# Edge-attribute loads on the sync queue: split into two separately issued parts and paced against the scatter-adds

A Trainium2 kernel in raw Bass, reviewed for correctness before it was run.

## The reference

~~~python
import numpy as np
import jax
import jax.numpy as jnp
def _softmax(x, axis=-1):
    return jax.nn.softmax(x, axis=axis)
def _gelu(x):
    return jax.nn.gelu(x, approximate=True)
def _silu(x):
    return jax.nn.silu(x)
def _sigmoid(x):
    return jax.nn.sigmoid(x)
def _layernorm(x, axis=-1, eps=1e-05):
    m = jnp.mean(x, axis=axis, keepdims=True)
    v = jnp.var(x, axis=axis, keepdims=True)
    return (x - m) / jnp.sqrt(v + eps)
def _scatter_add(tgt, idx, src, axis=0):
    return tgt.at[idx].add(src)
def _segment_sum(src, seg, n):
    return jax.ops.segment_sum(src, seg, n)
kernel_name = 'mk_gnn_resnorm_d1_gnn_r32_399ebe'
def setup_inputs(seed: int=0):
    np.random.seed(seed)
    _w = jnp.asarray
    def _rec_inputs():
        import jax
        import jax.numpy as jnp
        _gk = jax.random.key(seed)
        x = -1.686e-05 + 1 * jax.random.normal(jax.random.fold_in(_gk, 1), (50000, 160), jnp.float32)
        src = jax.random.randint(jax.random.fold_in(_gk, 2), (50000,), 0, 50000, jnp.int32)
        dst = jnp.minimum((50000 * jax.random.uniform(jax.random.fold_in(_gk, 3), (50000,)) ** 2.0).astype(jnp.int32), 49999)
        _o = jnp.argsort(dst, stable=True)
        src = src[_o]
        dst = dst[_o]
        edge_attr_32 = 0.000196303 + 1.00016 * jax.random.normal(jax.random.fold_in(_gk, 11), (50000, 32), jnp.float32)
        node_vec1 = -0.00915711 + 0.999674 * jax.random.normal(jax.random.fold_in(_gk, 13), (50000, 1), jnp.float32)
        return (x, src, dst, edge_attr_32, node_vec1)
    x, src, dst, edge_attr_32, node_vec1 = _rec_inputs()
    def _L0_gnn_setup():
        import jax, jax.numpy as jnp
        import numpy as np
        MUL0_N, MUL1_N = (64, 32)
        MUL0_E, MUL1_E = (8, 8)
        MUL0_H, MUL1_H = (64, 32)
        N_NODES, N_EDGES = (50000, 25000)
        D_NODE = MUL0_N + 3 * MUL1_N
        D_EDGE = MUL0_E + 3 * MUL1_E
        D_HID = MUL0_H + 3 * MUL1_H
        def _split(x, mul0, mul1):
            s = x[..., :mul0]
            v = x[..., mul0:].reshape(x.shape[0], mul1, 3)
            return (s, v)
        def fctp_messages(x, e, W1, W2, W3, W4):
            xs, xv = _split(x, MUL0_N, MUL1_N)
            es, ev = _split(e, MUL0_E, MUL1_E)
            inv_sqrt2 = 1.0 / np.sqrt(2.0)
            s1 = jnp.einsum('ea,eb,abc->ec', xs, es, W1) * (1.0 / np.sqrt(MUL0_N * MUL0_E))
            s2 = jnp.einsum('eai,ebi,abc->ec', xv, ev, W2) * (1.0 / (np.sqrt(3.0) * np.sqrt(MUL1_N * MUL1_E)))
            out_s = (s1 + s2) * inv_sqrt2
            v1 = jnp.einsum('ea,ebi,abc->eci', xs, ev, W3) * (1.0 / np.sqrt(MUL0_N * MUL1_E))
            v2 = jnp.einsum('eai,eb,abc->eci', xv, es, W4) * (1.0 / np.sqrt(MUL1_N * MUL0_E))
            out_v = (v1 + v2) * inv_sqrt2
            return jnp.concatenate([out_s, out_v.reshape(out_v.shape[0], -1)], axis=-1)
        key = jax.random.key(seed)
        ks = jax.random.split(key, 12)
        node_features = jax.random.normal(ks[0], (N_NODES, D_NODE), dtype=jnp.float32)
        edge_index = jax.random.randint(ks[1], (2, N_EDGES), 0, N_NODES, dtype=jnp.int64)
        edge_attr_tensor = jax.random.normal(ks[2], (N_EDGES, D_EDGE), dtype=jnp.float32)
        node_attr_scalar_raw = jax.random.normal(ks[3], (N_NODES, 1), dtype=jnp.float32)
        W1 = jax.random.normal(ks[4], (MUL0_N, MUL0_E, MUL0_H), dtype=jnp.float32)
        W2 = jax.random.normal(ks[5], (MUL1_N, MUL1_E, MUL0_H), dtype=jnp.float32)
        W3 = jax.random.normal(ks[6], (MUL0_N, MUL1_E, MUL1_H), dtype=jnp.float32)
        W4 = jax.random.normal(ks[7], (MUL1_N, MUL0_E, MUL1_H), dtype=jnp.float32)
        Wm = jax.random.normal(ks[8], (D_HID, D_HID), dtype=jnp.float32) / np.sqrt(D_HID)
        bm = jnp.zeros((D_HID,), dtype=jnp.float32)
        Wu = jax.random.normal(ks[9], (D_NODE + D_HID, D_NODE), dtype=jnp.float32) / np.sqrt(D_NODE + D_HID)
        bu = jnp.zeros((D_NODE,), dtype=jnp.float32)
        return {'node_features': node_features, 'edge_index': edge_index, 'edge_attr_tensor': edge_attr_tensor, 'node_attr_scalar_raw': node_attr_scalar_raw, 'W1': W1, 'W2': W2, 'W3': W3, 'W4': W4, 'Wm': Wm, 'bm': bm, 'Wu': Wu, 'bu': bu}
    _L0_gnn_all = _L0_gnn_setup()
    _L0_gnn_in = {k: v for k, v in _L0_gnn_all.items() if k in ('W1', 'W2', 'W3', 'W4', 'Wm', 'bm', 'Wu', 'bu')}
    del _L0_gnn_all
    return {'x': x, 'src': src, 'dst': dst, 'edge_attr_32': edge_attr_32, 'node_vec1': node_vec1, 'L0_gnn_W1': _L0_gnn_in['W1'], 'L0_gnn_W2': _L0_gnn_in['W2'], 'L0_gnn_W3': _L0_gnn_in['W3'], 'L0_gnn_W4': _L0_gnn_in['W4'], 'L0_gnn_Wm': _L0_gnn_in['Wm'], 'L0_gnn_bm': _L0_gnn_in['bm'], 'L0_gnn_Wu': _L0_gnn_in['Wu'], 'L0_gnn_bu': _L0_gnn_in['bu']}
def reference(x, src, dst, edge_attr_32, node_vec1, L0_gnn_W1, L0_gnn_W2, L0_gnn_W3, L0_gnn_W4, L0_gnn_Wm, L0_gnn_bm, L0_gnn_Wu, L0_gnn_bu):
    import jax
    import jax.numpy as jnp
    def _L0_gnn_ref(node_features, edge_index, edge_attr_tensor, node_attr_scalar_raw, W1, W2, W3, W4, Wm, bm, Wu, bu):
        import jax, jax.numpy as jnp
        import numpy as np
        MUL0_N, MUL1_N = (64, 32)
        MUL0_E, MUL1_E = (8, 8)
        MUL0_H, MUL1_H = (64, 32)
        N_NODES, N_EDGES = (50000, 25000)
        D_NODE = MUL0_N + 3 * MUL1_N
        D_EDGE = MUL0_E + 3 * MUL1_E
        D_HID = MUL0_H + 3 * MUL1_H
        def _split(x, mul0, mul1):
            s = x[..., :mul0]
            v = x[..., mul0:].reshape(x.shape[0], mul1, 3)
            return (s, v)
        def fctp_messages(x, e, W1, W2, W3, W4):
            xs, xv = _split(x, MUL0_N, MUL1_N)
            es, ev = _split(e, MUL0_E, MUL1_E)
            inv_sqrt2 = 1.0 / np.sqrt(2.0)
            s1 = jnp.einsum('ea,eb,abc->ec', xs, es, W1) * (1.0 / np.sqrt(MUL0_N * MUL0_E))
            s2 = jnp.einsum('eai,ebi,abc->ec', xv, ev, W2) * (1.0 / (np.sqrt(3.0) * np.sqrt(MUL1_N * MUL1_E)))
            out_s = (s1 + s2) * inv_sqrt2
            v1 = jnp.einsum('ea,ebi,abc->eci', xs, ev, W3) * (1.0 / np.sqrt(MUL0_N * MUL1_E))
            v2 = jnp.einsum('eai,eb,abc->eci', xv, es, W4) * (1.0 / np.sqrt(MUL1_N * MUL0_E))
            out_v = (v1 + v2) * inv_sqrt2
            return jnp.concatenate([out_s, out_v.reshape(out_v.shape[0], -1)], axis=-1)
        row, col = (edge_index[0], edge_index[1])
        tp = fctp_messages(node_features[col], edge_attr_tensor, W1, W2, W3, W4)
        messages = tp @ Wm + bm
        agg = jax.ops.segment_sum(messages, row, num_segments=N_NODES)
        upd = jnp.concatenate([node_features, agg], axis=-1) @ Wu + bu
        return node_features + upd
    edge_index = jnp.stack([src, dst])
    x = _layernorm(x + _L0_gnn_ref(x, edge_index, edge_attr_32, node_vec1, L0_gnn_W1, L0_gnn_W2, L0_gnn_W3, L0_gnn_W4, L0_gnn_Wm, L0_gnn_bm, L0_gnn_Wu, L0_gnn_bu), axis=-1)
    return x
_drawn_inputs = setup_inputs
def setup_inputs(seed=0):
    import zlib
    import numpy as np
    out = dict(_drawn_inputs(seed))
    spreads = {'L0_gnn_bm': (0.0, 0.1), 'L0_gnn_bu': (0.0, 0.1)}
    factors = {}
    for name, (base, spread) in spreads.items():
        noise = np.random.default_rng([zlib.crc32(name.encode()), seed]).standard_normal(out[name].shape)
        drawn = base * np.exp(spread * noise) if base else spread * noise
        out[name] = jnp.asarray(drawn.astype(out[name].dtype))
    for name, factor in factors.items():
        out[name] = (out[name] * factor).astype(out[name].dtype)
    return out
~~~

## The kernel before

This version passed the check below.

~~~python
import itertools
from contextlib import ExitStack
import concourse.bass as bass
from concourse import mybir
F32 = mybir.dt.float32
BF16 = mybir.dt.bfloat16
I32 = mybir.dt.int32
U32 = mybir.dt.uint32
ALU = mybir.AluOpType
ACT = mybir.ActivationFunctionType
P = 128
TILES = 4
M1 = 4
NODES_A = 8
GN = P * NODES_A
AHEAD = 16
AGG_BUFS = 3
Y_BUFS = 5
GE = P * TILES
D = 160
NS, NV, DE = 64, 32, 32
ET = 10
NPROD = 22
USES = 6
ROUNDS = 7
XW = 224
MW = D + 1
SET_ROWS = 8
EPS = 1e-5
PACKED = {"ident": P, "eye4": NV, "sum": NV, "trash": TILES, "dup": 2, "w1": 4 * NS, "w2": 2 * NS, "w3": P,
          "w4": 2 * NV, "wux_a": D, "wux_b": D}
def shift(group, by, m=M1):
    j, u = group
    return j + (u + by) // m, (u + by) % m
def number(group, m=M1):
    return group[0] * m + group[1]
def at_least(group, least, m=M1):
    return not isinstance(group[0], int) or number(group, m) >= least
def run_slots(engine, slot, first, last, loop_from, loop_to, m=M1):
    assert loop_from % m == 0 and loop_to % m == 0
    for s in range(first, loop_from):
        slot((s // m, s % m))
    with engine.Fori(loop_from // m, loop_to // m) as j:
        for u in range(m):
            slot((j, u))
    for s in range(loop_to, last):
        slot((s // m, s % m))
def build(nc, x, x_rows, x_t, dst_idx, src_idx, src_row, e_rep, packed, packed_first, bu, out):
    n_nodes = x.shape[0]
    n_groups = dst_idx.shape[0]
    n_rows = (n_nodes + 2 * P + 1 + P - 1) // P * P
    full = n_nodes // GN
    rest = (n_nodes - full * GN) // NODES_A
    n_out = full + (rest > 0)
    assert rest * NODES_A + full * GN == n_nodes and n_out > AHEAD
    agg = nc.dram_tensor("agg", [n_rows, D], F32, kind="Internal").ap()
    with ExitStack() as ctx:
        def sb(name, shape, dt=F32):
            return ctx.enter_context(nc.sbuf_tensor(name, shape, dt))
        def two(name, shape, dt=F32):
            return [sb(f"{name}{u}", shape, dt) for u in range(2)]
        def four(name, shape, dt=F32):
            return [sb(f"{name}{u}", shape, dt) for u in range(M1)]
        def sem(name):
            return ctx.enter_context(nc.semaphore(name))
        packed_sb = sb("packed_sb", [P, sum(PACKED.values())])
        at = dict(zip(PACKED, itertools.accumulate([0, *PACKED.values()])))
        part = lambda name: packed_sb[:, at[name]:at[name] + PACKED[name]]
        ident_sb, eye4_sb, sum_sb = part("ident"), part("eye4"), part("sum")
        trash_sb, dup_sb = part("trash"), part("dup")
        w1_sb = part("w1").rearrange("p (t c) -> p t c", t=4)
        w2_sb = part("w2").rearrange("p (t c) -> p t c", t=2)
        w3_sb = part("w3")
        w4_sb = part("w4").rearrange("p (t c) -> p t c", t=2)
        wux_a, wux_b = part("wux_a"), part("wux_b")
        taken_bf = sb("taken_bf", [P, 1], BF16)
        wc_s = sb("wc_s", [P, D])
        wc_v = sb("wc_v", [97, D])
        start_rows = sb("start_rows", [P, SET_ROWS * D])
        dst_sb = four("dst_sb", [P, TILES], I32)
        src_sb = four("src_sb", [P, TILES], I32)
        row_sb = four("row_sb", [P, GE], I32)
        e_sb = two("e_sb", [P, ET, GE])
        xg = two("xg", [P, TILES, XW])
        spread = sb("spread", [P, TILES, 3 * P])
        A_sb = two("A_sb", [P, GE])
        prod = two("prod", [P, NPROD, GE])
        S_sb = two("S_sb", [P, GE])
        V_sb = two("V_sb", [97, GE])
        neg_src = two("neg_src", [P, TILES])
        apart = sb("apart", [P, TILES, 2 * P])
        same = two("same", [P, TILES, 2 * P])
        met = two("met", [P, 2, P], BF16)
        msg = two("msg", [P, TILES, MW])
        summed = four("summed", [P, 2, 2 * MW])
        moved = sb("moved", [P, TILES])
        row_idx = four("row_idx", [P, TILES], I32)
        stage = prod[0][:, :, :].rearrange("p n e -> p (n e)")
        wm_a, wm_b = stage[:, 0:225], stage[0:32, 225:450]
        wu2_a, wu2_b = stage[:, 450:610], stage[0:32, 610:770]
        nodes = prod[0][:, :, :].rearrange("p n e -> p (n e)")
        NB = GN * D // P
        an = [nodes[:, b * NB:(b + 1) * NB] for b in range(AGG_BUFS)]
        yn = [nodes[:, (AGG_BUFS + b) * NB:(AGG_BUFS + b + 1) * NB] for b in range(Y_BUFS)]
        homes = [prod[1][:, :, :], e_sb[0][:, :, :], e_sb[1][:, :, :]]
        xT = [home.rearrange("p n e -> p (n e)")[:, b * NB:(b + 1) * NB]
              for home, count in zip(homes, (8, 4, 4)) for b in range(count)]
        assert len(xT) == AHEAD
        stats = two("stats", [P, NODES_A, 6])
        mv = two("mv", [P, NODES_A, 2])
        eps_sb = sb("eps_sb", [P, 1])
        std = two("std", [P, NODES_A])
        rstd = two("rstd", [P, NODES_A])
        shift_n = two("shift_n", [P, NODES_A])
        ps = ctx.enter_context(nc.psum_tensor("ps", [P, 8, 512], F32))
        M_BANK, S_BANK, V_BANK, T_BANK = 0, 2, 3, 4
        msg_ps = ps[:, M_BANK:M_BANK + 2, 0:2 * MW]
        def t_bank(g, k):
            return T_BANK + (g[1] * USES + k) % 4
        consts_in = sem("consts_in")
        start_rows_in = sem("start_rows_in")
        start_rows_set = sem("start_rows_set")
        table_set = [sem(f"table_set{u}") for u in range(6)]
        dst_in = [sem(f"dst_in{u}") for u in range(M1)]
        src_in = [sem(f"src_in{u}") for u in range(M1)]
        es_in = [sem(f"es_in{u}") for u in range(M1)]
        ev_in = [sem(f"ev_in{u}") for u in range(M1)]
        x_gathered = [sem(f"x_gathered{u}") for u in range(M1)]
        scattered = sem("scattered")
        xT_in = [sem(f"xT_in{b}") for b in range(AHEAD)]
        agg_in = [sem(f"agg_in{b}") for b in range(AGG_BUFS)]
        nodes_out = [sem(f"nodes_out{b}") for b in range(Y_BUFS)]
        pool_passed = sem("pool_passed")
        sp_passed = sem("sp_passed")
        wc_ready = sem("wc_ready")
        t_ready = sem("t_ready")
        rounds = sem("rounds")
        msg_ready = sem("msg_ready")
        summed_ready = sem("summed_ready")
        upd_ready = sem("upd_ready")
        scaled = sem("scaled")
        x_spread = sem("x_spread")
        A_copied = sem("A_copied")
        S_copied = sem("S_copied")
        V_copied = sem("V_copied")
        negated = sem("negated")
        apart_done = sem("apart_done")
        same_done = sem("same_done")
        msg_copied = sem("msg_copied")
        summed_copied = sem("summed_copied")
        std_done = sem("std_done")
        normed = sem("normed")
        setup_done = sem("setup_done")
        wc_copied = sem("wc_copied")
        multiplied = sem("multiplied")
        parts_added = sem("parts_added")
        idx_step = sem("idx_step")
        added = sem("added")
        stats_done = sem("stats_done")
        mv_done = sem("mv_done")
        dve_passed = sem("dve_passed")
        rstd_step = sem("rstd_step")
        CONSTS = 2
        PIECES = (n_rows // P + SET_ROWS - 1) // SET_ROWS
        PIECES_OUT = 6
        DVE_SETUP = 9
        def hold(engine, passed):
            engine.sem_inc(passed, 1)
        block = ctx.enter_context(nc.Block())
        @block.sync
        def _(sp):
            def load_e(g):
                if at_least(g, 2):
                    sp.wait_ge(multiplied, number(g) * USES - 2 * USES + 4)
                sp.dma_start(e_sb[g[1] % 2][:, 0:4, :], e_rep[number(g), :, 0:4, :].unsqueeze(0).to_broadcast([32, 4, 4, GE])
                             ).then_inc(es_in[g[1]], 16)
                if at_least(g, 2):
                    sp.wait_ge(multiplied, number(g) * USES - 2 * USES + 6)
                sp.dma_start(e_sb[g[1] % 2][:, 4:ET, :], e_rep[number(g), :, 4:ET, :].unsqueeze(0).to_broadcast([32, 4, ET - 4, GE])
                             ).then_inc(ev_in[g[1]], 16)
            def load_dst(g):
                if at_least(g, 4):
                    sp.wait_ge(x_gathered[g[1]], g[0] * 64)
                sp.dma_start(dst_sb[g[1]][:, :], dst_idx[number(g), :, :]).then_inc(dst_in[g[1]], 16)
            def load_src(g):
                if at_least(g, 4):
                    sp.wait_ge(idx_step, number(g) * 2 - 6)
                    hold(sp, sp_passed)
                    sp.wait_ge(apart_done, number(g) - 3)
                sp.dma_start(src_sb[g[1]][:, :], src_idx[number(g), :, :]).then_inc(src_in[g[1]], 16)
                sp.dma_start(row_sb[g[1]][:, :], src_row[number(g), :, :].to_broadcast([P, GE])).then_inc(src_in[g[1]], 16)
            def start_table(k):
                if k >= PIECES_OUT:
                    sp.wait_ge(table_set[k % PIECES_OUT], 16 * (k // PIECES_OUT))
                cols = slice(k * SET_ROWS * D, min((k + 1) * SET_ROWS, n_rows // P) * D)
                sp.dma_start(agg.rearrange("(p r) d -> p (r d)", p=P)[:, cols],
                             start_rows[:, 0:cols.stop - cols.start]).then_inc(table_set[k % PIECES_OUT], 16)
            def slot(s):
                live = lambda d: not isinstance(s[0], int) or 0 <= number(s) + d < n_groups
                if live(4):
                    load_dst(shift(s, 4))
                if live(1):
                    load_src(shift(s, 1))
                if live(2):
                    load_e(shift(s, 2))
                if isinstance(s[0], int) and number(s) < 4:
                    for k in range(PIECES * (number(s) + 4) // 8, PIECES * (number(s) + 5) // 8):
                        start_table(k)
            sp.dma_start(start_rows[:, 0:D], bu.to_broadcast([P, D])).then_inc(start_rows_in, 16)
            for b in range(4):
                load_dst((0, b))
            load_e((0, 0))
            load_src((0, 0))
            sp.wait_ge(start_rows_set, 1)
            for k in range(PIECES // 8):
                start_table(k)
            load_e((0, 1))
            for k in range(PIECES // 8, PIECES // 2):
                start_table(k)
            run_slots(sp, slot, 0, n_groups, 8, (n_groups - 4) // M1 * M1)
            def load_xT(n):
                if n >= AHEAD:
                    sp.wait_ge(upd_ready, n - AHEAD + 1)
                sp.dma_start(xT[n % AHEAD], x_t[n, :, :]).then_inc(xT_in[n % AHEAD], 16)
            def load_agg(n):
                if n >= AGG_BUFS:
                    sp.wait_ge(added, n - AGG_BUFS + 1)
                parts = rest if n == full else P
                sp.dma_start(an[n % AGG_BUFS][0:parts, :],
                             agg[n * GN:n * GN + parts * NODES_A, :].rearrange("(p s) d -> p (s d)", s=NODES_A)
                             ).then_inc(agg_in[n % AGG_BUFS], 16)
            sp.wait_ge(rounds, ROUNDS * n_groups)
            for n in range(AHEAD):
                load_xT(n)
            sp.wait_ge(scattered, 16 * TILES * n_groups)
            def ahead(n):
                return min(AHEAD + (n_out - AHEAD) * n // (n_out - 4), n_out)
            for n in range(n_out):
                load_agg(n)
                for m in range(ahead(max(n - 1, 0)), ahead(n)):
                    load_xT(m)
        @block.gpsimd
        def _(pool):
            def gather(g, q):
                if q == 0:
                    pool.wait_ge(dst_in[g[1]], g[0] * 16 + 16)
                    if at_least(g, 2):
                        pool.wait_ge(t_ready, number(g) * USES - 2 * USES + 1)
                        pool.wait_ge(x_spread, number(g) - 1)
                    hold(pool, pool_passed)
                nc.gpsimd.indirect_dma_start(
                    xg[g[1] % 2][:, q, :], None, x_rows,
                    bass.IndirectOffsetOnAxis(dst_sb[g[1]][:, q:q + 1].bitcast(U32), 0)
                ).then_inc(x_gathered[g[1]], 16)
            def scatter(g, q):
                if q == 0:
                    pool.wait_ge(summed_copied, number(g) + 1)
                    pool.wait_ge(idx_step, number(g) * 2 + 2)
                if q % 2 == 0:
                    if at_least(g, 1) or q:
                        pool.wait_ge(scattered, number(g) * 64 + q * 16)
                    else:
                        for u in range(PIECES_OUT):
                            pool.wait_ge(table_set[u], 16 * ((PIECES - u + PIECES_OUT - 1) // PIECES_OUT))
                    hold(pool, pool_passed)
                nc.gpsimd.indirect_dma_start(
                    agg, bass.IndirectOffsetOnAxis(row_idx[g[1]][:, q:q + 1].bitcast(U32), 0),
                    summed[g[1]][:, q // 2, q % 2 * MW:q % 2 * MW + D], None, compute_op=ALU.add).then_inc(scattered, 16)
            def slot(s):
                live = lambda d: not isinstance(s[0], int) or 0 <= number(s) + d < n_groups
                for pair in range(2):
                    if live(2):
                        gather(shift(s, 2), 2 * pair)
                        gather(shift(s, 2), 2 * pair + 1)
                    if live(-3):
                        scatter(shift(s, -3), 2 * pair)
                        scatter(shift(s, -3), 2 * pair + 1)
            run_slots(pool, slot, -2, n_groups + 3, 8, (n_groups - 2) // M1 * M1)
            for n in range(n_out):
                parts = rest if n == full else P
                pool.wait_ge(normed, n + 1)
                hold(pool, pool_passed)
                pool.dma_start(out[n * GN:n * GN + parts * NODES_A, :].rearrange("(p s) d -> p (s d)", s=NODES_A),
                               yn[n % Y_BUFS][0:parts, :]).then_inc(nodes_out[n % Y_BUFS], 16)
            for b in range(Y_BUFS):
                pool.wait_ge(nodes_out[b], 16 * ((n_out - b + Y_BUFS - 1) // Y_BUFS))
        @block.scalar
        def _(act):
            act.dma_start(stage[:, 0:770], packed_first).then_inc(consts_in, 16)
            act.dma_start(packed_sb[:, :], packed).then_inc(consts_in, 16)
            act.wait_ge(consts_in, 16 * CONSTS)
            half = 0.5 ** 0.5
            nc.scalar.mul(w1_sb[:, :, :], w1_sb[:, :, :], half / (64 * 8) ** 0.5).then_inc(scaled, 1)
            nc.scalar.mul(w2_sb[:, :, :], w2_sb[:, :, :], half / (3 * 32 * 8) ** 0.5).then_inc(scaled, 1)
            nc.scalar.mul(w3_sb[:, :], w3_sb[:, :], half / (64 * 8) ** 0.5).then_inc(scaled, 1)
            nc.scalar.mul(w4_sb[:, :, :], w4_sb[:, :, :], half / (32 * 8) ** 0.5).then_inc(scaled, 1)
            def spread_x(g):
                act.wait_ge(x_gathered[g[1]], g[0] * 64 + 64)
                if at_least(g, 1):
                    act.wait_ge(t_ready, number(g) * USES - USES + 4)
                nc.scalar.activation(spread[:, :, :].rearrange("p q (c r) -> p q c r", r=4),
                                     xg[g[1] % 2][:, :, P:XW].unsqueeze(3).to_broadcast([P, TILES, 3 * NV, 4]),
                                     ACT.Copy).then_inc(x_spread, 1)
            def copy_A(g):
                act.wait_ge(t_ready, number(g) * USES + 1)
                nc.scalar.activation(A_sb[g[1] % 2][:, :], ps[:, t_bank(g, 0), :], ACT.Copy).then_inc(A_copied, 1)
            def copy_S(g):
                act.wait_ge(rounds, number(g) * ROUNDS + ROUNDS)
                if at_least(g, 2):
                    act.wait_ge(msg_ready, number(g) - 1)
                nc.scalar.activation(S_sb[g[1] % 2][:, :], ps[:, S_BANK, :], ACT.Copy).then_inc(S_copied, 1)
            def copy_V(g):
                act.wait_ge(rounds, number(g) * ROUNDS + ROUNDS)
                nc.scalar.activation(V_sb[g[1] % 2][0:96, :], ps[0:96, V_BANK, :], ACT.Copy).then_inc(V_copied, 1)
            def negate(g):
                act.wait_ge(src_in[g[1]], g[0] * 32 + 32)
                if at_least(g, 2):
                    act.wait_ge(apart_done, number(g) - 1)
                nc.scalar.activation(neg_src[g[1] % 2][:, :], src_sb[g[1]][:, :], ACT.Copy, scale=-1.0).then_inc(negated, 1)
            def find_apart(g):
                act.wait_ge(negated, number(g) + 1)
                if at_least(g, 1):
                    act.wait_ge(same_done, number(g) * 2)
                for q in range(TILES):
                    pair = row_sb[g[1]][:, q // 2 * 2 * P:q // 2 * 2 * P + 2 * P]
                    last = nc.scalar.activation(apart[:, q, :], pair, ACT.Abs, bias=neg_src[g[1] % 2][:, q:q + 1])
                last.then_inc(apart_done, 1)
            def find_same(g):
                act.wait_ge(apart_done, number(g) + 1)
                if at_least(g, 2):
                    act.wait_ge(summed_ready, number(g) - 1)
                nc.scalar.activation(same[g[1] % 2][:, :, :], apart[:, :, :], ACT.Relu, bias=1.0,
                                     scale=-1.0).then_inc(same_done, 1)
                nc.scalar.activation(met[g[1] % 2][:, :, :], apart[:, 0:TILES:2, P:2 * P], ACT.Relu, bias=1.0,
                                     scale=-1.0).then_inc(same_done, 1)
            def copy_msg(g):
                act.wait_ge(msg_ready, number(g) + 1)
                if at_least(g, 2):
                    act.wait_ge(summed_ready, number(g) - 1)
                nc.scalar.activation(msg[g[1] % 2][:, :, 0:D].rearrange("p (a b) d -> p a b d", a=2),
                                     msg_ps.rearrange("p a (b d) -> p a b d", b=2)[:, :, :, 0:D],
                                     ACT.Copy).then_inc(msg_copied, 1)
            def copy_summed(g):
                act.wait_ge(summed_ready, number(g) + 1)
                if at_least(g, 4):
                    act.wait_ge(scattered, number(g) * 64 - 192)
                nc.scalar.activation(summed[g[1]][:, :, :], msg_ps, ACT.Copy).then_inc(summed_copied, 1)
            def slot(s):
                live = lambda d: not isinstance(s[0], int) or 0 <= number(s) + d < n_groups
                if live(-2):
                    copy_S(shift(s, -2))
                    copy_V(shift(s, -2))
                    find_apart(shift(s, -2))
                if live(1):
                    spread_x(shift(s, 1))
                if live(-2):
                    find_same(shift(s, -2))
                    copy_msg(shift(s, -2))
                if live(-1):
                    negate(shift(s, -1))
                if live(1):
                    copy_A(shift(s, 1))
                if live(-2):
                    copy_summed(shift(s, -2))
            run_slots(act, slot, -1, n_groups + 2, 8, (n_groups - 1) // M1 * M1)
            def normalize(n):
                parts, y, v = rest if n == full else P, yn[n % Y_BUFS], n % 2
                act.wait_ge(rstd_step, n * 2 + 2)
                for q in range(NODES_A):
                    cols = slice(q * D, (q + 1) * D)
                    last = nc.scalar.activation(y[0:parts, cols], y[0:parts, cols], ACT.Identity,
                                                bias=shift_n[v][0:parts, q:q + 1], scale=rstd[v][0:parts, q:q + 1])
                last.then_inc(normed, 1)
            def root(n):
                parts, v = rest if n == full else P, n % 2
                act.wait_ge(mv_done, (n + 1) * NODES_A)
                if n >= 2:
                    act.wait_ge(rstd_step, n * 2 - 2)
                nc.scalar.activation(std[v][0:parts], mv[v][0:parts, :, 1], ACT.Sqrt,
                                     bias=eps_sb[0:parts, :]).then_inc(std_done, 1)
            for n in range(n_out):
                if n:
                    normalize(n - 1)
                root(n)
            normalize(n_out - 1)
        @block.vector
        def _(dve):
            nc.vector.memset(taken_bf[:, :], 2.0 ** 104).then_inc(setup_done, 1)
            dve.wait_ge(start_rows_in, 16)
            nc.vector.tensor_copy(start_rows[:, D:SET_ROWS * D].rearrange("p (r d) -> p r d", d=D),
                                  start_rows[:, 0:D].unsqueeze(1).to_broadcast([P, SET_ROWS - 1, D])
                                  ).then_inc(start_rows_set, 1)
            nc.vector.memset(eps_sb[:, :], EPS).then_inc(setup_done, 1)
            for u in range(2):
                nc.vector.memset(V_sb[u][96:97, :], 1.0).then_inc(setup_done, 1)
            dve.wait_ge(consts_in, 16 * CONSTS)
            for u in range(2):
                nc.vector.tensor_copy(msg[u][:, :, D], dup_sb[:, 0:1].to_broadcast([P, TILES])).then_inc(setup_done, 1)
            nc.vector.scalar_tensor_tensor(wux_a[:, 0:P], ident_sb[:, :], 2.0, wux_a[:, 0:P],
                                           ALU.mult, ALU.add).then_inc(setup_done, 1)
            nc.vector.scalar_tensor_tensor(wux_b[:, P:D], eye4_sb[:, :], 2.0, wux_b[:, P:D],
                                           ALU.mult, ALU.add).then_inc(setup_done, 1)
            dve.wait_ge(wc_ready, 1)
            nc.vector.tensor_copy(wc_s[:, :], ps[:, M_BANK, 0:D]).then_inc(wc_copied, 1)
            nc.vector.tensor_copy(wc_v[:, :], ps[0:97, M_BANK + 1, 0:D]).then_inc(wc_copied, 1)
            dve.wait_ge(setup_done, DVE_SETUP - 1)
            nc.vector.memset(moved[:, :], 0.0).then_inc(setup_done, 1)
            def times_xs(g):
                dve.wait_ge(A_copied, number(g) + 1)
                dve.wait_ge(es_in[g[1]], g[0] * 16 + 16)
                if at_least(g, 2):
                    dve.wait_ge(rounds, number(g) * ROUNDS - 2 * ROUNDS + 4)
                nc.vector.tensor_tensor(prod[g[1] % 2][:, 0:4, :],
                                        ps[:, t_bank(g, 0), :].unsqueeze(1).to_broadcast([P, 4, GE]),
                                        e_sb[g[1] % 2][:, 0:4, :], ALU.mult).then_inc(multiplied, 1)
            def times_xv(g, i):
                dve.wait_ge(t_ready, number(g) * USES + 2 + i)
                if i == 0:
                    dve.wait_ge(ev_in[g[1]], g[0] * 16 + 16)
                    if at_least(g, 2):
                        dve.wait_ge(rounds, number(g) * ROUNDS - ROUNDS)
                edge = e_sb[g[1] % 2][:, 0:6 + 2 * i, :] if i == 0 else e_sb[g[1] % 2][:, 0:ET, :]
                pairs = edge.rearrange("p (a b) e -> p a (b e)", b=2)
                nc.vector.tensor_tensor(prod[g[1] % 2][:, 4 + 4 * i:8 + 4 * i, :].rearrange("p (a b) e -> p a b e", b=2),
                                        ps[:, t_bank(g, 1 + i), :].unsqueeze(1).unsqueeze(1).to_broadcast([P, 2, 2, GE]),
                                        pairs[:, 0:3 + i:2 + i, :].rearrange("p a (b e) -> p a b e", b=2),
                                        ALU.mult).then_inc(multiplied, 1)
            def times_y(g):
                dve.wait_ge(t_ready, number(g) * USES + 6)
                first = t_bank(g, 4)
                nc.vector.tensor_tensor(prod[g[1] % 2][:, 16:22, :].rearrange("p (f i) e -> p f i e", f=2),
                                        ps[:, first:first + 2, :].unsqueeze(2).to_broadcast([P, 2, 3, GE]),
                                        e_sb[g[1] % 2][:, 4:ET, :].rearrange("p (i f) e -> p f i e", f=2),
                                        ALU.mult).then_inc(multiplied, 2)
            def add_parts(g, step):
                dve.wait_ge(multiplied, number(g) * USES + 3 + step)
                if step == 0:
                    total, more = prod[g[1] % 2][:, 6:8, :], prod[g[1] % 2][:, 10:12, :]
                else:
                    dve.wait_ge(parts_added, number(g) * 2 + 1)
                    total, more = prod[g[1] % 2][:, 6, :], prod[g[1] % 2][:, 14, :]
                nc.vector.tensor_tensor(total, total, more, ALU.add).then_inc(parts_added, 1)
            def rows(g, step):
                n = number(g)
                if step == 0:
                    dve.wait_ge(summed_copied, n + 1)
                    if at_least(g, 1):
                        dve.wait_ge(idx_step, n * 2)
                    nc.vector.scalar_tensor_tensor(moved[:, :].rearrange("p (a b) -> p a b", a=2),
                                                   summed[g[1]][:, :, D:2 * MW:MW], dup_sb[:, 1:2],
                                                   trash_sb[:, :].rearrange("p (a b) -> p a b", a=2),
                                                   ALU.is_ge, ALU.mult).then_inc(idx_step, 1)
                    return
                dve.wait_ge(idx_step, n * 2 + 1)
                dve.wait_ge(src_in[g[1]], g[0] * 32 + 32)
                if at_least(g, 4):
                    dve.wait_ge(scattered, n * 64 - 192)
                nc.vector.tensor_tensor(row_idx[g[1]][:, :], moved[:, :], src_sb[g[1]][:, :],
                                        ALU.max).then_inc(idx_step, 1)
            dve.wait_ge(setup_done, DVE_SETUP)
            def slot(s):
                live = lambda d: not isinstance(s[0], int) or 0 <= number(s) + d < n_groups
                if live(0):
                    times_xs(s)
                if live(-3):
                    rows(shift(s, -3), 0)
                    rows(shift(s, -3), 1)
                if live(0):
                    times_xv(s, 0)
                    times_xv(s, 1)
                    add_parts(s, 0)
                    times_xv(s, 2)
                    add_parts(s, 1)
                    times_y(s)
            run_slots(dve, slot, 0, n_groups + 3, 8, n_groups // M1 * M1)
            def add_agg(n):
                parts, b = rest if n == full else P, 4 * (n % 2)
                dve.wait_ge(upd_ready, n + 1)
                dve.wait_ge(agg_in[n % AGG_BUFS], 16 * (n // AGG_BUFS) + 16)
                if n >= Y_BUFS:
                    dve.wait_ge(nodes_out[n % Y_BUFS], 16 * (n // Y_BUFS))
                nc.vector.tensor_tensor(yn[n % Y_BUFS][0:parts].rearrange("p (a e) -> p a e", a=4),
                                        ps[0:parts, b:b + 4, 0:2 * D],
                                        an[n % AGG_BUFS][0:parts].rearrange("p (a e) -> p a e", a=4),
                                        ALU.add).then_inc(added, 1)
            def scale_and_shift(n):
                parts, v = rest if n == full else P, n % 2
                dve.wait_ge(std_done, n + 1)
                if n >= 2:
                    dve.wait_ge(normed, n - 1)
                nc.vector.reciprocal(rstd[v][0:parts], std[v][0:parts]).then_inc(rstd_step, 1)
                dve.wait_ge(rstd_step, n * 2 + 1)
                nc.vector.scalar_tensor_tensor(shift_n[v][0:parts], mv[v][0:parts, :, 0], -1.0,
                                               rstd[v][0:parts], ALU.mult, ALU.mult).then_inc(rstd_step, 1)
            def moments(n):
                parts, v, y = rest if n == full else P, n % 2, yn[n % Y_BUFS]
                dve.wait_ge(added, n + 1)
                for q in range(NODES_A):
                    nc.vector.bn_stats(stats[v][0:parts, q, :], y[0:parts, q * D:(q + 1) * D]).then_inc(stats_done, 1)
                if n >= 2:
                    dve.wait_ge(rstd_step, n * 2 - 2)
                for q in range(NODES_A):
                    dve.wait_ge(stats_done, n * NODES_A + q + 1)
                    nc.vector.bn_aggr(mv[v][0:parts, q, :], stats[v][0:parts, q, :]).then_inc(mv_done, 1)
            for n in range(n_out):
                add_agg(n)
                if n:
                    scale_and_shift(n - 1)
                moments(n)
            scale_and_shift(n_out - 1)
        @block.tensor
        def _(pe):
            pe.wait_ge(consts_in, 16 * CONSTS)
            nc.tensor.matmul(ps[:, M_BANK, 0:D], wm_a[:, 0:P], wu2_a, start=True, stop=False)
            nc.tensor.matmul(ps[:, M_BANK, 0:D], wm_b[:, 0:P], wu2_b, start=False, stop=True)
            nc.tensor.matmul(ps[0:97, M_BANK + 1, 0:D], wm_a[:, P:225], wu2_a, start=True, stop=False)
            nc.tensor.matmul(ps[0:97, M_BANK + 1, 0:D], wm_b[:, P:225], wu2_b, start=False,
                             stop=True).then_inc(wc_ready, 1)
            pe.wait_ge(wc_copied, 2)
            pe.wait_ge(setup_done, DVE_SETUP)
            pe.wait_ge(scaled, 4)
            def bank_free(g, k):
                if not isinstance(g[0], int) or number(g) * USES + k >= 4:
                    pe.wait_ge(multiplied, number(g) * USES + k - 3)
            def transpose_xs(g):
                pe.wait_ge(x_gathered[g[1]], g[0] * 64 + 64)
                bank_free(g, 0)
                for q in range(TILES):
                    last = nc.tensor.transpose(ps[:, t_bank(g, 0), q * P:(q + 1) * P], xg[g[1] % 2][:, q, 0:P],
                                               ident_sb[:, :])
                last.then_inc(t_ready, 1)
            def transpose_xv(g, i):
                pe.wait_ge(x_spread, number(g) + 1)
                bank_free(g, 1 + i)
                for q in range(TILES):
                    last = nc.tensor.transpose(ps[:, t_bank(g, 1 + i), q * P:(q + 1) * P],
                                               spread[:, q, i * P:(i + 1) * P], ident_sb[:, :])
                last.then_inc(t_ready, 1)
            def times_w3(g):
                pe.wait_ge(A_copied, number(g) + 1)
                bank_free(g, 5)
                for f in range(2):
                    nc.tensor.matmul(ps[:, t_bank(g, 4 + f), :], w3_sb[64 * f:64 * f + 64, :],
                                     A_sb[g[1] % 2][64 * f:64 * f + 64, :], start=True, stop=True).then_inc(t_ready, 1)
            def vectors(g, i, tile, w, start=False, stop=False):
                return nc.tensor.matmul(ps[32 * i:32 * i + 32, V_BANK, :], w, prod[g[1] % 2][:, tile, :],
                                        start=start, stop=stop)
            def scalars(g, quarter, k, half, start=False, stop=False):
                tile = (0, 1, 2, 3, 6, 7, 15)[k]
                w = w1_sb[:, k, :] if k < 4 else w2_sb[:, min(k - 4, 1), :]
                return nc.tensor.matmul(ps[32 * quarter:32 * quarter + 32, S_BANK, :], w[:, 32 * half:32 * half + 32],
                                        prod[g[1] % 2][:, tile, :], start=start, stop=stop)
            def round_w1(g):
                pe.wait_ge(multiplied, number(g) * USES + 1)
                if at_least(g, 1):
                    pe.wait_ge(S_copied, number(g))
                for quarter in range(3):
                    scalars(g, quarter, quarter, 1, start=True)
                scalars(g, 3, 0, 0, start=True).then_inc(rounds, 1)
            def round_w4(g, f):
                if f == 0:
                    pe.wait_ge(multiplied, number(g) * USES + 4)
                    if at_least(g, 1):
                        pe.wait_ge(V_copied, number(g))
                for i in range(3):
                    vectors(g, i, 4 + 4 * i + f, w4_sb[:, f, :], start=f == 0)
                scalars(g, 3, 1 + f, 0).then_inc(rounds, 1)
            def round_w2(g):
                pe.wait_ge(parts_added, number(g) * 2 + 2)
                for quarter in range(3):
                    scalars(g, quarter, 3 + quarter, 1, stop=quarter > 0)
                scalars(g, 3, 3, 0).then_inc(rounds, 1)
            def round_y(g, f):
                if f == 0:
                    pe.wait_ge(multiplied, number(g) * USES + 6)
                for i in range(3):
                    vectors(g, i, 16 + 3 * f + i, sum_sb[:, :], stop=f == 1)
                scalars(g, 3, 4 + f, 0).then_inc(rounds, 1)
            def round_rest(g):
                scalars(g, 0, 6, 1, stop=True)
                scalars(g, 3, 6, 0, stop=True).then_inc(rounds, 1)
            def messages(g):
                pe.wait_ge(S_copied, number(g) + 1)
                pe.wait_ge(V_copied, number(g) + 1)
                if at_least(g, 1):
                    pe.wait_ge(summed_copied, number(g))
                for q in range(TILES):
                    to = msg_ps[:, q // 2, q % 2 * MW:q % 2 * MW + D]
                    nc.tensor.matmul(to, S_sb[g[1] % 2][:, q * P:(q + 1) * P], wc_s[:, :], start=True, stop=False)
                    last = nc.tensor.matmul(to, V_sb[g[1] % 2][:, q * P:(q + 1) * P], wc_v[:, :], start=False, stop=True)
                last.then_inc(msg_ready, 1)
            def sum_same(g):
                pe.wait_ge(msg_copied, number(g) + 1)
                pe.wait_ge(same_done, number(g) * 2 + 2)
                eq, m = same[g[1] % 2], msg[g[1] % 2]
                for pair in range(2):
                    a, b = 2 * pair, 2 * pair + 1
                    nc.tensor.matmul(msg_ps[:, pair, 0:MW], eq[:, a, 0:P], m[:, a, :], start=True, stop=False)
                    nc.tensor.matmul(msg_ps[:, pair, 0:D], eq[:, b, 0:P], m[:, b, 0:D], start=False, stop=True)
                    nc.tensor.matmul(msg_ps[:, pair, MW:2 * MW], eq[:, b, P:2 * P], m[:, b, :], start=True, stop=False)
                    last = nc.tensor.matmul(msg_ps[:, pair, 2 * MW - 1:2 * MW], met[g[1] % 2][:, pair, :], taken_bf[:, :],
                                            start=False, stop=True)
                last.then_inc(summed_ready, 1)
            def slot(s):
                live = lambda d: not isinstance(s[0], int) or 0 <= number(s) + d < n_groups
                before, two_before, after = shift(s, -1), shift(s, -2), shift(s, 1)
                if live(0):
                    transpose_xv(s, 1)
                    transpose_xv(s, 2)
                if live(-1):
                    round_w1(before)
                    round_w4(before, 0)
                if live(-2):
                    messages(two_before)
                if live(0):
                    times_w3(s)
                if live(-1):
                    round_w4(before, 1)
                if live(1):
                    transpose_xs(after)
                if live(-1):
                    round_w2(before)
                if live(1):
                    transpose_xv(after, 0)
                if live(-2):
                    sum_same(two_before)
                if live(-1):
                    round_y(before, 0)
                    round_y(before, 1)
                    round_rest(before)
            run_slots(pe, slot, -1, n_groups + 2, 8, (n_groups - 1) // M1 * M1)
            pe.wait_ge(summed_copied, n_groups)
            for n in range(n_out):
                pe.wait_ge(xT_in[n % AHEAD], 16 * (n // AHEAD) + 16)
                if n >= 2:
                    pe.wait_ge(added, n - 1)
                for half in range(2):
                    for r in range(4):
                        to = ps[:, 4 * (n % 2) + r, half * D:(half + 1) * D]
                        q = 2 * r + half
                        nc.tensor.matmul(to, xT[n % AHEAD][:, q * P:(q + 1) * P], wux_a[:, :], start=True, stop=False)
                    for r in range(4):
                        to = ps[:, 4 * (n % 2) + r, half * D:(half + 1) * D]
                        rows, cols = slice(32 * r, 32 * r + 32), slice(GN + half * P, GN + half * P + P)
                        last = nc.tensor.matmul(to, xT[n % AHEAD][rows, cols], wux_b[rows, :], start=False, stop=True)
                last.then_inc(upd_ready, 1)
def component(tile, r):
    return 4 * (r >= 2) + (tile + 2 * (r & 1)) % 4
def constants(n_nodes):
    import numpy as np
    r = np.arange(P)
    sum_select = (r[:, None] // 4 == np.arange(NV)[None, :]).astype(np.float32)
    weight = 3.0 ** (64 - r)
    trash = n_nodes + 1 + r[:, None] + P * (np.arange(TILES)[None, :] % 2)
    return {"ident": np.eye(P, dtype=np.float32), "eye4": np.tile(np.eye(NV, dtype=np.float32), (4, 1)),
            "sum": sum_select, "dup": np.stack([weight, 2 * weight], 1).astype(np.float32),
            "trash": trash.astype(np.float32)}
def kernel(x, src, dst, edge_attr_32, node_vec1, L0_gnn_W1, L0_gnn_W2, L0_gnn_W3, L0_gnn_W4,
           L0_gnn_Wm, L0_gnn_bm, L0_gnn_Wu, L0_gnn_bu):
    import numpy as np
    import concourse.bacc as bacc
    from concourse.bass_utils import run_bass_kernel_spmd
    x, src, dst, e = (np.asarray(a) for a in (x, src, dst, edge_attr_32))
    W1, W2, W3, W4, Wm, bm, Wu, bu = (np.asarray(a) for a in (
        L0_gnn_W1, L0_gnn_W2, L0_gnn_W3, L0_gnn_W4, L0_gnn_Wm, L0_gnn_bm, L0_gnn_Wu, L0_gnn_bu))
    n_nodes, n_edges = x.shape[0], src.shape[0]
    groups = (n_edges + GE - 1) // GE
    pad = groups * GE - n_edges
    src_p = np.concatenate([src, np.full(pad, n_nodes, src.dtype)])
    dst_p = np.concatenate([dst, np.zeros(pad, dst.dtype)])
    e_p = np.concatenate([e, np.zeros((pad, DE), e.dtype)])
    vec = 64 + 3 * np.arange(NV)[None, :] + np.arange(3)[:, None]
    rows = np.concatenate([Wm[32:64]] * 3 + [Wm[0:32], Wm[vec.reshape(-1)], bm[None, :]])
    ahead = (np.arange(NS) + 2) % NS
    cols = np.concatenate([np.arange(NS), ahead, vec.reshape(-1)])
    es = np.array([[component(t, r) for t in range(4)] for r in range(4)])
    ev = np.array([[8 + 3 * (4 * f + r) + i for i in range(3) for f in range(2)] for r in range(4)])
    e_t = e_p.reshape(groups, P, TILES, DE).transpose(0, 3, 2, 1).reshape(groups, DE, GE)
    p = np.arange(P)
    xs_of = np.concatenate([np.arange(NS), ahead])
    node_groups = (n_nodes + GN - 1) // GN
    x_p = np.concatenate([x, np.zeros((node_groups * GN - n_nodes, D), x.dtype)]
                         ).reshape(node_groups, P, 4, 2, D)
    parts = {
        "w1": np.stack([W1[xs_of, es[p % 4, t]] for t in range(4)], 1),
        "w2": np.stack([W2[p // 4, 4 * f + p % 4] for f in range(2)], 1),
        "w3": np.concatenate([W3[:, 0:4].transpose(0, 2, 1).reshape(NS, P),
                              W3[ahead][:, 4:8].transpose(0, 2, 1).reshape(NS, P)]),
        "w4": np.stack([W4[p // 4, es[p % 4, f]] for f in range(2)], 1),
        "wux_a": Wu[:P], "wux_b": np.tile(Wu[P:D], (4, 1)),
        **constants(n_nodes),
    }
    wm_t = rows.T
    low = lambda a: np.concatenate([a, np.zeros((P - a.shape[0], a.shape[1]), a.dtype)])
    arrays = {
        "x": x,
        "x_rows": x[:, cols],
        "x_t": np.concatenate([
            x_p[..., :P].transpose(0, 4, 2, 3, 1).reshape(node_groups, P, GN),
            x_p[..., P:].transpose(0, 2, 4, 3, 1).reshape(node_groups, P, 2 * P)], axis=2),
        "dst_idx": dst_p.reshape(groups, P, TILES),
        "src_idx": src_p.reshape(groups, P, TILES),
        "src_row": src_p.reshape(groups, P, TILES).transpose(0, 2, 1).reshape(groups, 1, GE),
        "e_rep": e_t[:, np.concatenate([es, ev], 1), :],
        "packed": np.concatenate([parts[name].reshape(P, PACKED[name]) for name in PACKED], 1),
        "packed_first": np.concatenate([wm_t[:P], low(wm_t[P:]), Wu[D:D + P], low(Wu[D + P:])], 1),
        "bu": bu.reshape(1, D),
    }
    nc = bacc.Bacc("TRN2", target_bir_lowering=False, num_devices=1)
    feeds, aps = {}, []
    for name, a in arrays.items():
        a = np.ascontiguousarray(a)
        feeds[f"in_{name}"] = a
        aps.append(nc.dram_tensor(f"in_{name}", a.shape, mybir.dt.from_np(a.dtype), kind="ExternalInput").ap())
    out = nc.dram_tensor("out", [n_nodes, D], F32, kind="ExternalOutput").ap()
    build(nc, *aps, out)
    result = run_bass_kernel_spmd(nc, [feeds], core_ids=[0])
    return result.results[0]["out"]
~~~

## The change

The edge-attribute load of each group is split into a scalar part (`load_es`, tiles 0 to 3) and a vector part (`load_ev`, tiles 4 to 9). The vector part is issued one slot ahead and the scalar part two slots ahead, so each buffer half is refilled once its last reader has finished. In the steady loop both parts also wait for chosen points of the scatter-add sequence through `scattered`, so the large loads fall between the small scatter DMAs instead of crowding them. `hold` makes the sync engine pass each wait before it goes on to the load.

~~~diff
--- before.py
+++ after.py
@@ -168,15 +168,24 @@
             engine.sem_inc(passed, 1)
         block = ctx.enter_context(nc.Block())
         @block.sync
         def _(sp):
-            def load_e(g):
+            def load_es(g):
                 if at_least(g, 2):
                     sp.wait_ge(multiplied, number(g) * USES - 2 * USES + 4)
+                    hold(sp, sp_passed)
+                if at_least(g, 10):
+                    sp.wait_ge(scattered, number(g) * 64 - 5 * 64 + 48)
+                    hold(sp, sp_passed)
                 sp.dma_start(e_sb[g[1] % 2][:, 0:4, :], e_rep[number(g), :, 0:4, :].unsqueeze(0).to_broadcast([32, 4, 4, GE])
                              ).then_inc(es_in[g[1]], 16)
+            def load_ev(g):
                 if at_least(g, 2):
                     sp.wait_ge(multiplied, number(g) * USES - 2 * USES + 6)
+                    hold(sp, sp_passed)
+                if at_least(g, 9):
+                    sp.wait_ge(scattered, number(g) * 64 - 4 * 64 + 16)
+                    hold(sp, sp_passed)
                 sp.dma_start(e_sb[g[1] % 2][:, 4:ET, :], e_rep[number(g), :, 4:ET, :].unsqueeze(0).to_broadcast([32, 4, ET - 4, GE])
                              ).then_inc(ev_in[g[1]], 16)
             def load_dst(g):
                 if at_least(g, 4):
@@ -200,22 +209,26 @@
                 if live(4):
                     load_dst(shift(s, 4))
                 if live(1):
                     load_src(shift(s, 1))
+                if live(1) and at_least(s, 1):
+                    load_ev(shift(s, 1))
                 if live(2):
-                    load_e(shift(s, 2))
+                    load_es(shift(s, 2))
                 if isinstance(s[0], int) and number(s) < 4:
                     for k in range(PIECES * (number(s) + 4) // 8, PIECES * (number(s) + 5) // 8):
                         start_table(k)
             sp.dma_start(start_rows[:, 0:D], bu.to_broadcast([P, D])).then_inc(start_rows_in, 16)
             for b in range(4):
                 load_dst((0, b))
-            load_e((0, 0))
+            load_es((0, 0))
+            load_ev((0, 0))
             load_src((0, 0))
             sp.wait_ge(start_rows_set, 1)
             for k in range(PIECES // 8):
                 start_table(k)
-            load_e((0, 1))
+            load_es((0, 1))
+            load_ev((0, 1))
             for k in range(PIECES // 8, PIECES // 2):
                 start_table(k)
             run_slots(sp, slot, 0, n_groups, 8, (n_groups - 4) // M1 * M1)
             def load_xT(n):
~~~

## The check

The check is the build for the chip, then a run in the instruction-level simulator with its race detector on. The run must end, and the outputs must be finite and agree with the reference within bounds. The ways it can end:

A. it passes
B. a data race: two accesses to the same memory (SBUF, PSUM or DRAM) that nothing orders, a PSUM bank conflict among them
C. a semaphore race: a wait that different increments can meet, or an increment or clear that is not ordered with a wait and can change what the wait sees
D. deadlock or hang: instructions wait on each other for ever, whether the build finds the cycle, the simulator stops, or the run times out
E. NaN or inf turns up in an output or on the way
F. wrong values: finite, but they differ from the reference by more than the check allows
G. a read of memory that was never written or still holds another tile's data, or an access out of bounds
H. the build refuses the kernel: no space, an operand or instruction that the hardware rules do not allow, or a check of the builder such as low-precision accumulation
I. the chip stops the program with an error

## The review, before the run

**New waits on `scattered` (least trust).** Only the scatter DMAs raise this semaphore, by 16 each, four per group. In `scatter`, the pool waits only under `if q % 2 == 0`, for `number(g) * 64 + q * 16`. Scatters 0 and 1 of a group are therefore in flight together, and so are 2 and 3.

For group k, the values at which nothing is in flight are 64k, 64k+32 and 64k+64. Every older wait sits on such a value:
- The pool waits on multiples of 32.
- `copy_summed` and `rows` wait on `n * 64 - 192`.
- The tail of the sync engine waits on `16 * TILES * n_groups`.

The new waits do not. `load_es` waits for `number(g) * 64 - 5 * 64 + 48`. At g = 10 that is 368 = 64·5 + 48, halfway through the pair q = 2, 3 of group 5. `load_ev` waits for `number(g) * 64 - 4 * 64 + 16`. At g = 9 that is 336 = 64·5 + 16, halfway through the pair q = 0, 1 of group 5.

Scatter 2 alone, scatter 3 alone, or a share of each can meet the first wait. The second has the same choice between scatters 0 and 1. Sharing the pool queue does not settle it: the Trainium skill's DMA page says completion is not ordered between such DMAs and asks for one semaphore per in-flight slot. Other parts of the kernel follow that with six `table_set` semaphores and one `xT_in`, `agg_in` or `nodes_out` per buffer.

No data depends on which scatter finished, since the wait only paces. The numbers would be right, but a detector that checks semaphores would still object. The first such wait is in loop slot 8, where `load_ev` takes g = 9.

**`e_sb` overwrites: safe.**
- Tiles 0 to 3 are read by `times_xs` and by `times_xv` 0 and 1. Tiles 8 and 9 are read by `times_xv` 2, and `times_y` reads tiles 4 to 9.
- `load_es(g)` waits for `multiplied` at 6(g−2)+4, after all three `times_xv` of g−2.
- `load_ev(g)` waits for 6(g−2)+6, after `times_y`. These thresholds are unchanged.

**`es_in`, `ev_in` counts: safe.** Each gets one load per group on one of four semaphores. The next load on the same semaphore is four groups later and follows the vector engine's wait through `multiplied`.

**Coverage: safe.** The prologue loads both parts of groups 0 and 1. `live(1) and at_least(s, 1)` gives vector parts 2 to 97, and `live(2)` gives scalar parts 2 to 97. With 98 groups the loop covers slots 8 to 91, so the largest index in it is 95.

**Lost transitive ordering: safe.** A slot now ends after `multiplied` reaches 6s+4, not 6s+6. `load_dst` is protected by `x_gathered`, and `load_src` by `idx_step` and `apart_done`. `load_xT` waits for all `rounds`, which follow every product.

**Deadlock: none found.**
- Sync slot s waits for scatters of group s−3, issued in pool slot s.
- Those need `rows(s-3)` in vector slot s, after `times_xs(s)`, whose scalar load came in sync slot s−2.
- The gather ahead of them needs `load_dst(s+2)`, also from sync slot s−2, and `transpose_xs(s)`, which needs vector slot s−1 and so `load_ev(s-1)` from sync slot s−2.
- Nothing leads back to sync slot s.
- In the start phase no new `scattered` wait applies to es(9) or ev(8), so the table fill cannot be blocked by it.

**Build, shapes, numerics: safe.** The DMA patterns are the old ones, split between two functions. `sp_passed` has no waiter, and `scattered` ends at 6272. Symbolic thresholds of the same form already exist. No arithmetic changes.

The doubt left is whether the detector treats two DMAs of one queue as ordered. The kernel separates duplicate rows across each scatter pair, which suggests that they count as concurrent.

Chances: A 27%, B 2%, C 65%, D 3%, E 0.5%, F 1%, G 0.5%, H 0.5%, I 0.5%.

Forecast: C

## The result

The version failed with a semaphore race.

~~~text
SemaphoreRace: SP (I-297) waits for semaphore $129 scattered >= 336, which can be met by Pool (I-949) (incremented it to 240), Pool (I-952) (incremented it to 256), Pool (I-969) (incremented it to 272), Pool (I-972) (incremented it to 288), Pool (I-983) (incremented it to 304), Pool (I-986) (incremented it to 320), Pool (I-1036) (incremented it to 336) and also by Pool (I-949) (incremented it to 240), Pool (I-952) (incremented it to 256), Pool (I-969) (incremented it to 272), Pool (I-972) (incremented it to 288), Pool (I-983) (incremented it to 304), Pool (I-986) (incremented it to 320), Pool (I-1039) (incremented it to 352): on hardware the wait may pass after either.
~~~

## The repair

A later version passed the same check. Against the failing version:

~~~diff
--- before.py
+++ after.py
@@ -126,7 +126,8 @@
         es_in = [sem(f"es_in{u}") for u in range(M1)]
         ev_in = [sem(f"ev_in{u}") for u in range(M1)]
         x_gathered = [sem(f"x_gathered{u}") for u in range(M1)]
-        scattered = sem("scattered")
+        scattered_a = sem("scattered_a")
+        scattered_b = sem("scattered_b")
         xT_in = [sem(f"xT_in{b}") for b in range(AHEAD)]
         agg_in = [sem(f"agg_in{b}") for b in range(AGG_BUFS)]
         nodes_out = [sem(f"nodes_out{b}") for b in range(Y_BUFS)]
@@ -174,7 +175,7 @@
                     sp.wait_ge(multiplied, number(g) * USES - 2 * USES + 4)
                     hold(sp, sp_passed)
                 if at_least(g, 10):
-                    sp.wait_ge(scattered, number(g) * 64 - 5 * 64 + 48)
+                    sp.wait_ge(scattered_a, number(g) * 32 - 5 * 32 + 32)
                     hold(sp, sp_passed)
                 sp.dma_start(e_sb[g[1] % 2][:, 0:4, :], e_rep[number(g), :, 0:4, :].unsqueeze(0).to_broadcast([32, 4, 4, GE])
                              ).then_inc(es_in[g[1]], 16)
@@ -183,7 +184,7 @@
                     sp.wait_ge(multiplied, number(g) * USES - 2 * USES + 6)
                     hold(sp, sp_passed)
                 if at_least(g, 9):
-                    sp.wait_ge(scattered, number(g) * 64 - 4 * 64 + 16)
+                    sp.wait_ge(scattered_a, number(g) * 32 - 4 * 32 + 16)
                     hold(sp, sp_passed)
                 sp.dma_start(e_sb[g[1] % 2][:, 4:ET, :], e_rep[number(g), :, 4:ET, :].unsqueeze(0).to_broadcast([32, 4, ET - 4, GE])
                              ).then_inc(ev_in[g[1]], 16)
@@ -245,7 +246,8 @@
             sp.wait_ge(rounds, ROUNDS * n_groups)
             for n in range(AHEAD):
                 load_xT(n)
-            sp.wait_ge(scattered, 16 * TILES * n_groups)
+            sp.wait_ge(scattered_a, 32 * n_groups)
+            sp.wait_ge(scattered_b, 32 * n_groups)
             def ahead(n):
                 return min(AHEAD + (n_out - AHEAD) * n // (n_out - 4), n_out)
             for n in range(n_out):
@@ -271,14 +273,16 @@
                     pool.wait_ge(idx_step, number(g) * 2 + 2)
                 if q % 2 == 0:
                     if at_least(g, 1) or q:
-                        pool.wait_ge(scattered, number(g) * 64 + q * 16)
+                        pool.wait_ge(scattered_a, number(g) * 32 + q * 8)
+                        pool.wait_ge(scattered_b, number(g) * 32 + q * 8)
                     else:
                         for u in range(PIECES_OUT):
                             pool.wait_ge(table_set[u], 16 * ((PIECES - u + PIECES_OUT - 1) // PIECES_OUT))
                     hold(pool, pool_passed)
                 nc.gpsimd.indirect_dma_start(
                     agg, bass.IndirectOffsetOnAxis(row_idx[g[1]][:, q:q + 1].bitcast(U32), 0),
-                    summed[g[1]][:, q // 2, q % 2 * MW:q % 2 * MW + D], None, compute_op=ALU.add).then_inc(scattered, 16)
+                    summed[g[1]][:, q // 2, q % 2 * MW:q % 2 * MW + D], None, compute_op=ALU.add
+                ).then_inc(scattered_b if q % 2 else scattered_a, 16)
             def slot(s):
                 live = lambda d: not isinstance(s[0], int) or 0 <= number(s) + d < n_groups
                 for pair in range(2):
@@ -356,7 +360,8 @@
             def copy_summed(g):
                 act.wait_ge(summed_ready, number(g) + 1)
                 if at_least(g, 4):
-                    act.wait_ge(scattered, number(g) * 64 - 192)
+                    act.wait_ge(scattered_a, number(g) * 32 - 96)
+                    act.wait_ge(scattered_b, number(g) * 32 - 96)
                 nc.scalar.activation(summed[g[1]][:, :, :], msg_ps, ACT.Copy).then_inc(summed_copied, 1)
             def slot(s):
                 live = lambda d: not isinstance(s[0], int) or 0 <= number(s) + d < n_groups
@@ -467,7 +472,8 @@
                 dve.wait_ge(idx_step, n * 2 + 1)
                 dve.wait_ge(src_in[g[1]], g[0] * 32 + 32)
                 if at_least(g, 4):
-                    dve.wait_ge(scattered, n * 64 - 192)
+                    dve.wait_ge(scattered_a, n * 32 - 96)
+                    dve.wait_ge(scattered_b, n * 32 - 96)
                 nc.vector.tensor_tensor(row_idx[g[1]][:, :], moved[:, :], src_sb[g[1]][:, :],
                                         ALU.max).then_inc(idx_step, 1)
             dve.wait_ge(setup_done, DVE_SETUP)
~~~

## Why

**The fault.** `load_ev` gained the line `sp.wait_ge(scattered, number(g) * 64 - 4 * 64 + 16)`. All scatter-adds raise `scattered` by 16, four per group. The pool engine waits on `scattered` only under `if q % 2 == 0`, for `number(g) * 64 + q * 16`. It therefore issues scatters 0 and 1 of a group with no wait between them, and likewise scatters 2 and 3.

The count identifies finished scatters only where no pair is half done, which is at 64k, 64k + 32 and 64k + 64. The new threshold lies inside a pair.

**The message, worked out.** The sync engine's loop starts at slot 8, and that slot calls `load_ev(shift(s, 1))`, so g = 9. The threshold is 9·64 − 4·64 + 16 = 336 = 64·5 + 16. Before group 5 the pool waits for 320, so groups 0 to 4 are complete. It then issues scatter 0 and scatter 1 of group 5.

The two sets in the message agree up to the increment to 320. They differ only in the last entry: `Pool (I-1036) (incremented it to 336)` in one and `Pool (I-1039) (incremented it to 352)` in the other. By value these are the first and second scatter of group 5. Starting from 320, either one alone lifts the semaphore to 336. Hence "on hardware the wait may pass after either". Sharing the pool queue did not count as an order between them.

`load_es` has the same defect in `number(g) * 64 - 5 * 64 + 48`. At g = 10 this is 368 = 64·5 + 48, between scatters 2 and 3 of group 5. It comes after `load_ev` in the same slot. The message shown names only the first wait, so no report for this one is on record.

**The repair.** The increment becomes `.then_inc(scattered_b if q % 2 else scattered_a, 16)`, so the two members of a pair count on different semaphores. The pool now waits before each pair but the first of group 0 for both `scattered_a` and `scattered_b` at `number(g) * 32 + q * 8`. That gives 32g before scatter 0 and 32g + 16 before scatter 2. Each semaphore therefore has at most one scatter in flight, and every multiple of 16 has one meaning.

The two pacing waits move to `scattered_a` and keep their points:
- `number(g) * 32 - 4 * 32 + 16` at g = 9 is 176 = 32·5 + 16, which is scatter 0 of group 5.
- `number(g) * 32 - 5 * 32 + 32` at g = 10 is 192 = 32·5 + 32, which is scatter 2 of group 5.

This is a cure and not a silencing, because only one DMA can now bring either wait to its value.

The doubled waits in `copy_summed`, in `rows` and at the sync engine's tail only carry over waits that already sat on group boundaries. They had no part in the fault, but the split semaphore makes them necessary. The division of `load_e` into two functions, the issue order and the added `hold` calls are kept from the failing version in the later version that passed.

**Not settled.** The evidence does not say why the message's list begins at 240. Moving the old thresholds to pair boundaries, for example + 32 in both waits, should also remove the ambiguity; not run.

## On a chip

The wait could pass at an unintended point: the Trainium skill's DMA page says that with two DMAs in flight on one semaphore a wait can pass before the earlier one has fully landed, because engine completions of the later one fill the count. By the code no wrong value would follow, because the refilled halves of `e_sb` are guarded by `multiplied` and the `scattered` wait only times the load. No chip run is shown.

## The review in hindsight

The review named the cause and chose the right letter. The deciding step was to list the values at which nothing is in flight, "64k, 64k+32 and 64k+64", and then to place 336 and 368 against that list. It also named the wait that the tool reported: "The first such wait is in loop slot 8, where `load_ev` takes g = 9."

Its remaining doubt was "whether the detector treats two DMAs of one queue as ordered". The message settles that, since both scatters of the pair are listed as able to meet the wait. The review kept the harmless data path apart from the semaphore rule, which stopped correct values from being taken for a pass. One detail of its `e_sb` list was off without effect: `times_xv` reads tiles 0 and 1 for all three i, and tiles 2 and 3 only `times_xs` reads; the threshold 6(g−2)+4 covers all of these.

## What to carry to other kernels

When a change adds a wait on a semaphore that already exists, list which increments can be in flight together and at which counts none are. A threshold between two such increments can fail the check even when it only paces work and no data depends on it. Issue from one queue does not order DMA completions. If a point inside a pair is wanted, give each member of the pair its own semaphore, and make every older wait on the old one wait on both.
